# Re-ordered ScalarE and TensorE instruction streams for the pipelined group steps, with the residual matmul split out of the un-transpose

A Trainium2 kernel in raw Bass, reviewed for correctness before it was run.

## The reference

~~~python
import numpy as np
import jax
import jax.numpy as jnp
def _softmax(x, axis=-1):
    return jax.nn.softmax(x, axis=axis)
def _gelu(x):
    return jax.nn.gelu(x, approximate=True)
def _silu(x):
    return jax.nn.silu(x)
def _sigmoid(x):
    return jax.nn.sigmoid(x)
def _layernorm(x, axis=-1, eps=1e-05):
    m = jnp.mean(x, axis=axis, keepdims=True)
    v = jnp.var(x, axis=axis, keepdims=True)
    return (x - m) / jnp.sqrt(v + eps)
def _scatter_add(tgt, idx, src, axis=0):
    return tgt.at[idx].add(src)
def _segment_sum(src, seg, n):
    return jax.ops.segment_sum(src, seg, n)
kernel_name = 'mk_recurrent_d1_jaxref_r8_56b3d5'
def setup_inputs(seed: int=0):
    np.random.seed(seed)
    _w = jnp.asarray
    def _L0_attn_setup():
        import jax, jax.numpy as jnp
        import numpy as np
        B, L, H, U = (4, 512, 128, 128)
        key = jax.random.key(seed)
        k0, k1, k2, k3 = jax.random.split(key, 4)
        inputs = jax.random.normal(k0, (B, L, H), dtype=jnp.float32)
        W_rkv = jax.random.normal(k1, (H, 3 * U), dtype=jnp.float32) / np.sqrt(H)
        b_rkv = jnp.zeros((3 * U,), dtype=jnp.float32)
        W_o = jax.random.normal(k2, (U, H), dtype=jnp.float32) / np.sqrt(U)
        b_o = jnp.zeros((H,), dtype=jnp.float32)
        r_min, r_max = (0.9, 0.999)
        u = jax.random.uniform(k3, (U,), dtype=jnp.float32)
        nu_log = jnp.log(-0.5 * jnp.log(u * (r_max ** 2 - r_min ** 2) + r_min ** 2))
        gamma_log = jnp.zeros((U,), dtype=jnp.float32)
        return {'inputs': inputs, 'W_rkv': W_rkv, 'b_rkv': b_rkv, 'W_o': W_o, 'b_o': b_o, 'nu_log': nu_log, 'gamma_log': gamma_log}
    _L0_attn_in = _L0_attn_setup()
    def _L0_ffn_setup():
        import jax, jax.numpy as jnp
        import numpy as np
        BLOCK_SIZE = 32
        FP6_E2M3_MAX = 7.5
        def _build_fp6_e2m3_grid():
            vals = set()
            for bits in range(64):
                s = bits >> 5 & 1
                e = bits >> 3 & 3
                m = bits & 7
                v = m / 8.0 if e == 0 else (1.0 + m / 8.0) * 2.0 ** (e - 1)
                vals.add(-v if s else v)
            return np.array(sorted(vals), dtype=np.float32)
        _GRID = jnp.asarray(_build_fp6_e2m3_grid())
        def _nearest_on_grid(x, grid):
            idx = jnp.clip(jnp.searchsorted(grid, x), 0, grid.shape[0] - 1)
            idx_lo = jnp.maximum(idx - 1, 0)
            v_hi = grid[idx]
            v_lo = grid[idx_lo]
            return jnp.where(jnp.abs(x - v_lo) <= jnp.abs(x - v_hi), v_lo, v_hi)
        def _mx_quantize(t, eps=1e-30):
            rows, K = t.shape
            blocks = t.reshape(rows, K // BLOCK_SIZE, BLOCK_SIZE)
            scales = jnp.maximum(jnp.max(jnp.abs(blocks), axis=-1) / FP6_E2M3_MAX, eps)
            q = _nearest_on_grid(blocks / scales[..., None], _GRID)
            return (q, scales)
        key = jax.random.key(seed)
        k1, k2, k3 = jax.random.split(key, 3)
        x = jax.random.normal(k1, (8, 1024, 128), dtype=jnp.float32)
        weight = jax.random.normal(k2, (128, 128), dtype=jnp.float32) * 0.02
        bias = jax.random.normal(k3, (128,), dtype=jnp.float32) * 0.02
        return {'x': x, 'weight': weight, 'bias': bias}
    _L0_ffn_in = _L0_ffn_setup()
    _d = {'L0_attn_inputs': _L0_attn_in['inputs'], 'L0_attn_W_rkv': _L0_attn_in['W_rkv'], 'L0_attn_b_rkv': _L0_attn_in['b_rkv'], 'L0_attn_W_o': _L0_attn_in['W_o'], 'L0_attn_b_o': _L0_attn_in['b_o'], 'L0_attn_nu_log': _L0_attn_in['nu_log'], 'L0_attn_gamma_log': _L0_attn_in['gamma_log'], 'L0_ffn_weight': _L0_ffn_in['weight'], 'L0_ffn_bias': _L0_ffn_in['bias']}
    _x0 = _d['L0_attn_inputs']
    _d['L0_attn_inputs'] = jax.random.normal(jax.random.fold_in(jax.random.key(seed), 1), (16, 512, 128), dtype=_x0.dtype)
    del _x0
    return _d
def reference(L0_attn_inputs, L0_attn_W_rkv, L0_attn_b_rkv, L0_attn_W_o, L0_attn_b_o, L0_attn_nu_log, L0_attn_gamma_log, L0_ffn_weight, L0_ffn_bias):
    def _L0_attn_ref(inputs, W_rkv, b_rkv, W_o, b_o, nu_log, gamma_log):
        import jax, jax.numpy as jnp
        import numpy as np
        B, L, H, U = (4, 512, 128, 128)
        rkv = jnp.einsum('blh,hu->blu', inputs, W_rkv) + b_rkv
        r, k, v = jnp.split(rkv, 3, axis=-1)
        r = jax.nn.sigmoid(r)
        k = jnp.exp(k)
        kv = k * v
        u = jnp.concatenate([kv, k], axis=-1)
        nu = jnp.exp(jnp.concatenate([nu_log, nu_log]))
        gamma = jnp.exp(nu_log + gamma_log) - 1.0
        lam = jnp.exp(-nu)
        a = jnp.broadcast_to(lam, u.shape)
        def combine(c1, c2):
            a1, x1 = c1
            a2, x2 = c2
            return (a1 * a2, x1 * a2 + x2)
        _, y = jax.lax.associative_scan(combine, (a, u), axis=1)
        u1, u2 = jnp.split(y, 2, axis=-1)
        x = (u1 + gamma * kv) / (u2 + gamma * k + 1e-06) * r
        return jnp.einsum('blu,uh->blh', x, W_o) + b_o
    def _L0_ffn_ref(x, weight, bias):
        import jax, jax.numpy as jnp
        import numpy as np
        BLOCK_SIZE = 32
        FP6_E2M3_MAX = 7.5
        def _build_fp6_e2m3_grid():
            vals = set()
            for bits in range(64):
                s = bits >> 5 & 1
                e = bits >> 3 & 3
                m = bits & 7
                v = m / 8.0 if e == 0 else (1.0 + m / 8.0) * 2.0 ** (e - 1)
                vals.add(-v if s else v)
            return np.array(sorted(vals), dtype=np.float32)
        _GRID = jnp.asarray(_build_fp6_e2m3_grid())
        def _nearest_on_grid(x, grid):
            idx = jnp.clip(jnp.searchsorted(grid, x), 0, grid.shape[0] - 1)
            idx_lo = jnp.maximum(idx - 1, 0)
            v_hi = grid[idx]
            v_lo = grid[idx_lo]
            return jnp.where(jnp.abs(x - v_lo) <= jnp.abs(x - v_hi), v_lo, v_hi)
        def _mx_quantize(t, eps=1e-30):
            rows, K = t.shape
            blocks = t.reshape(rows, K // BLOCK_SIZE, BLOCK_SIZE)
            scales = jnp.maximum(jnp.max(jnp.abs(blocks), axis=-1) / FP6_E2M3_MAX, eps)
            q = _nearest_on_grid(blocks / scales[..., None], _GRID)
            return (q, scales)
        batch_shape = x.shape[:-1]
        in_features = x.shape[-1]
        x2 = x.astype(jnp.float32).reshape(-1, in_features)
        w2 = weight.astype(jnp.float32)
        xq, xs = _mx_quantize(x2)
        wq, ws = _mx_quantize(w2)
        xd = (xq * xs[..., None]).reshape(x2.shape)
        wd = (wq * ws[..., None]).reshape(w2.shape)
        out = xd @ wd.T + bias
        return out.reshape(*batch_shape, -1)
    x = L0_attn_inputs
    xn = _layernorm(x, axis=-1)
    s = _L0_attn_ref(xn, L0_attn_W_rkv, L0_attn_b_rkv, L0_attn_W_o, L0_attn_b_o, L0_attn_nu_log, L0_attn_gamma_log)
    g = _silu(_L0_ffn_ref(xn, L0_ffn_weight, L0_ffn_bias))
    x = x + s * g
    return x
_drawn_inputs = setup_inputs
def setup_inputs(seed=0):
    import zlib
    import numpy as np
    out = dict(_drawn_inputs(seed))
    spreads = {'L0_attn_b_rkv': (0.0, 0.8), 'L0_attn_b_o': (0.0, 0.647), 'L0_attn_gamma_log': (0.0, 2.0)}
    factors = {'L0_attn_W_rkv': 3.136, 'L0_attn_W_o': 3.097, 'L0_attn_nu_log': 64.0, 'L0_ffn_bias': 8.0}
    for name, (base, spread) in spreads.items():
        noise = np.random.default_rng([zlib.crc32(name.encode()), seed]).standard_normal(out[name].shape)
        drawn = base * np.exp(spread * noise) if base else spread * noise
        out[name] = jnp.asarray(drawn.astype(out[name].dtype))
    for name, factor in factors.items():
        out[name] = (out[name] * factor).astype(out[name].dtype)
    return out
~~~

## The kernel before

This version passed the check below.

~~~python
import concourse.bass as bass
from concourse import mybir
from contextlib import ExitStack
def build(nc, x_in, w_rkv, b_rkv, w_o, b_o, nu_log, gamma_log, w_ffn, b_ffn, out):
    f32, fp8 = mybir.dt.float32, mybir.dt.float8e4
    ALU, ACT, AX = mybir.AluOpType, mybir.ActivationFunctionType, mybir.AxisListType
    SEQS, L, D = x_in.shape
    P = 128
    TPP = L // P
    W = TPP * D
    GS = 4
    NG = SEQS // GS
    TILES = GS * TPP
    QB = 32
    BPS = W // QB
    BPW = D // QB
    FP6_MAX = 7.5
    EPS_LN, EPS_SCALE, EPS_DEN = 1e-5, 1e-30, 1e-6
    FP8_SHIFT = 64.0
    DEN_SCALE = 2.0 ** -32
    LN_EXP_SET, SILU_TANH_SET = 6, 18
    x_v = x_in.rearrange("s (p j) f -> p s (j f)", j=TPP)
    out_v = out.rearrange("s (p j) f -> p s (j f)", j=TPP)
    ctx = ExitStack()
    with ctx:
        def sb(name, shape, dt=f32):
            return ctx.enter_context(nc.sbuf_tensor(name, shape, dt))
        def ps(name):
            return ctx.enter_context(nc.psum_tensor(name, [P, W], f32))
        def sem(name):
            return ctx.enter_context(nc.semaphore(name))
        x_all = sb("x_all", [P, SEQS * W])
        xnT_all = sb("xnT_all", [P, SEQS * W])
        xdT_all = sb("xdT_all", [P, SEQS * W])
        stats = sb("stats", [P, TILES, 6])
        mean2 = sb("mean2", [P, TILES])
        negmean = sb("negmean", [P, TILES])
        mdiff = sb("mdiff", [P, TILES])
        m2 = sb("m2", [P, TILES])
        var = sb("var", [P, TILES])
        rstd = sb("rstd", [P, TILES])
        shift = sb("shift", [P, TILES])
        xn = sb("xn", [P, GS, W])
        absmax = sb("absmax", [P, GS * BPS])
        scale = sb("scale", [P, GS * BPS])
        iscale = sb("iscale", [P, GS * BPS])
        q = sb("q", [P, GS, W], fp8)
        xd = sb("xd", [P, GS, W])
        k = sb("k", [P, GS, W])
        kv = sb("kv", [P, GS, W])
        num = sb("num", [P, GS, W])
        den = sb("den", [P, GS, W])
        mixed = sb("mixed", [P, GS, W])
        recept = sb("recept", [P, GS, W])
        gate = sb("gate", [P, GS, W])
        wrkv_sb = sb("wrkv_sb", [P, 3 * D])
        wo_sb = sb("wo_sb", [P, D])
        wos_sb = sb("wos_sb", [P, D])
        wf_sb = sb("wf_sb", [P, D])
        wq = sb("wq", [P, D], fp8)
        wd = sb("wd", [P, D])
        wdT = sb("wdT", [P, D])
        wmax = sb("wmax", [P, BPW])
        wscale = sb("wscale", [P, BPW])
        wiscale = sb("wiscale", [P, BPW])
        ident = sb("ident", [P, P])
        cols = sb("cols", [P, 7])
        b_r, b_k, b_v, b_oc, b_f, nu, gl = (cols[:, c:c + 1] for c in range(7))
        half_br = sb("half_br", [P, 1])
        nu_gl = sb("nu_gl", [P, 1])
        exp_nu = sb("exp_nu", [P, 1])
        lam = sb("lam", [P, 1])
        gam1 = sb("gam1", [P, 1])
        gam = sb("gam", [P, 1])
        eps_ln_den = sb("eps_ln_den", [P, 1])
        minus_half = sb("minus_half", [P, TILES])
        turned_ps = [ps("turned_ps0"), ps("turned_ps1")]
        k_ps, v_ps = ps("k_ps"), ps("v_ps")
        r_ps, z_ps, s_ps, o_ps = ps("r_ps"), ps("z_ps"), ps("s_ps"), ps("o_ps")
        w_loaded = sem("w_loaded")
        cols_loaded = sem("cols_loaded")
        ident_zero = sem("ident_zero")
        ident_ready = sem("ident_ready")
        consts_ready = sem("consts_ready")
        nu_gl_ready = sem("nu_gl_ready")
        exps_ready = sem("exps_ready")
        wd_ready = sem("wd_ready")
        wdT_done = sem("wdT_done")
        wdT_ready = sem("wdT_ready")
        wos_ready = sem("wos_ready")
        wchain = sem("wchain")
        act_chain = sem("act_chain")
        x_first = [sem(f"x_first{s}") for s in range(GS)]
        x_loaded = sem("x_loaded")
        stored = sem("stored")
        stats_done = sem("stats_done")
        moments = sem("moments")
        var_ready = sem("var_ready")
        rstd_ready = sem("rstd_ready")
        shift_ready = sem("shift_ready")
        xn_ready = sem("xn_ready")
        absmax_ready = sem("absmax_ready")
        scale_ready = sem("scale_ready")
        iscale_ready = sem("iscale_ready")
        q_ready = sem("q_ready")
        xd_ready = sem("xd_ready")
        turned = sem("turned")
        turned_ready = sem("turned_ready")
        k_done = sem("k_done")
        v_done = sem("v_done")
        r_done = sem("r_done")
        z_done = sem("z_done")
        s_done = sem("s_done")
        o_done = sem("o_done")
        k_ready = sem("k_ready")
        kv_ready = sem("kv_ready")
        y2_ready = sem("y2_ready")
        y1_ready = sem("y1_ready")
        den_ready = sem("den_ready")
        num_ready = sem("num_ready")
        ln_ready = sem("ln_ready")
        inv_ready = sem("inv_ready")
        ratio_ready = sem("ratio_ready")
        recept_ready = sem("recept_ready")
        gate_ready = sem("gate_ready")
        mixed_ready = sem("mixed_ready")
        gated_ready = sem("gated_ready")
        result_ready = sem("result_ready")
        block = ctx.enter_context(nc.Block())
        def calls_before(g):
            return g + (GS - 1)
        def seq(g, s):
            return bass.ds(g * (GS * W) + s * W, W)
        def xn_turn(g, s):
            return g * (2 * GS) + (s + 1)
        def xd_turn(g, s):
            return g * (2 * GS) + (GS + s + 1)
        def positive(count):
            return type(count) is not int or count > 0
        late_recept, late_gate = xn, xd
        late_r = [r_ps, k_ps, r_ps, k_ps]
        late_z = [z_ps, v_ps, z_ps, v_ps]
        late_s = [turned_ps[0], s_ps, turned_ps[0], s_ps]
        late_o = [turned_ps[1], o_ps, turned_ps[1], o_ps]
        last_s = [s_ps, s_ps, turned_ps[0], s_ps]
        last_o = [o_ps, o_ps, turned_ps[1], o_ps]
        def blocks(ap):
            return ap.rearrange("p (b i) -> p b i", i=QB)
        def spread(ap):
            n = ap.shape[1]
            return ap.rearrange("p (b i) -> p b i", i=1).to_broadcast([P, n, QB])
        @block.sync
        def _(sp):
            for s in range(GS):
                sp.dma_start(x_all[:, s * W:(s + 1) * W], x_v[:, s, :]).then_inc(x_first[s], 16)
            sp.dma_start(wrkv_sb[:, :], w_rkv).then_inc(w_loaded, 16)
            sp.dma_start(wf_sb[:, :], w_ffn).then_inc(w_loaded, 16)
            sp.dma_start(wo_sb[:, :], w_o).then_inc(w_loaded, 16)
            for g in range(1, NG):
                sp.dma_start(x_all[:, g * GS * W:(g + 1) * GS * W].rearrange("p (s n) -> p s n", s=GS),
                             x_v[:, g * GS:(g + 1) * GS, :]).then_inc(x_loaded, 16)
                sp.wait_ge(x_loaded, g * 16)
            with sp.Fori(0, NG) as g:
                for s in range(GS):
                    sp.wait_ge(result_ready, g * GS + (s + 1))
                    sp.dma_start(out_v[:, bass.ds(g * GS + s, 1), :].rearrange("p s n -> p (s n)"),
                                 x_all[:, seq(g, s)]).then_inc(stored, 16)
            sp.wait_ge(stored, SEQS * 16)
        @block.gpsimd
        def _(pool):
            nc.gpsimd.memset(ident[:, :], 0.0).then_inc(ident_zero, 1)
            nc.gpsimd.memset(minus_half[:, :], -0.5).then_inc(ident_zero, 1)
            pool.wait_ge(ident_zero, 2)
            nc.gpsimd.affine_select(out=ident[:, :], in_=ident[:, :], compare_op=ALU.not_equal, fill=1.0, base=0,
                                    pattern=[[-1, P]], channel_multiplier=1).then_inc(ident_ready, 1)
            def inv_std(lo, hi, calls):
                pool.wait_ge(var_ready, calls + 1)
                nc.gpsimd.tensor_tensor(rstd[:, lo:hi], var[:, lo:hi], minus_half[:, lo:hi], ALU.pow)\
                    .then_inc(rstd_ready, 1)
                pool.wait_ge(rstd_ready, calls + 1)
                nc.gpsimd.tensor_tensor(shift[:, lo:hi], negmean[:, lo:hi], rstd[:, lo:hi], ALU.mult)\
                    .then_inc(shift_ready, 1)
            def dequantise(g):
                if type(g) is int and g == 0:
                    for s in range(GS):
                        pool.wait_ge(q_ready, s + 1)
                        nc.gpsimd.tensor_tensor(blocks(xd[:, s, :]), blocks(q[:, s, :]),
                                                spread(scale[:, s * BPS:(s + 1) * BPS]), ALU.mult)\
                            .then_inc(xd_ready, 1)
                    return
                pool.wait_ge(ident_ready, 1)
                pool.wait_ge(q_ready, calls_before(g) + 1)
                nc.gpsimd.tensor_tensor(blocks(xd[:, :, :].rearrange("p s n -> p (s n)")),
                                        blocks(q[:, :, :].rearrange("p s n -> p (s n)")),
                                        spread(scale[:, :]), ALU.mult).then_inc(xd_ready, 1)
            def ratio(g, s, first=False):
                n = g * GS + (s + 1)
                pool.wait_ge(inv_ready, n)
                pool.wait_ge(num_ready, n)
                if not first:
                    pool.wait_ge(s_done, n - GS)
                nc.gpsimd.tensor_tensor(mixed[:, s, :], num[:, s, :], den[:, s, :], ALU.mult).then_inc(ratio_ready, 1)
            def step(g, first=False, last=False):
                if not (first or last):
                    inv_std(0, TILES, calls_before(g + 1))
                if first:
                    pool.wait_ge(xn_ready, GS)
                    inv_std(0, TILES, calls_before(1))
                    dequantise(0)
                    ratio(0, 0, first)
                    ratio(0, 1, first)
                    ratio(0, 2, first)
                else:
                    ratio(g - 1, GS - 1)
                    for s in range(GS - 1):
                        ratio(g, s)
                if not last:
                    dequantise(g + 1)
            for s in range(GS):
                inv_std(s * TPP, (s + 1) * TPP, s)
            step(0, first=True)
            with pool.Fori(1, NG - 1) as g:
                step(g)
            step(NG - 1, last=True)
            ratio(NG - 1, GS - 1)
        @block.vector
        def _(dve):
            def statistics(g, lo, hi, calls):
                for j in range(lo, hi):
                    if type(g) is int and g == 0:
                        if j % TPP == 0:
                            dve.wait_ge(x_first[j // TPP], 16)
                    elif j == 0:
                        dve.wait_ge(x_loaded, g * 16)
                    ins = nc.vector.bn_stats(stats[:, j, :], x_all[:, bass.ds(g * (GS * W) + j * D, D)])
                ins.then_inc(stats_done, 1)
                dve.wait_ge(stats_done, calls + 1)
                even_mean, odd_mean = stats[:, lo:hi, 1], stats[:, lo:hi, 4]
                even_m2, odd_m2 = stats[:, lo:hi, 2], stats[:, lo:hi, 5]
                nc.vector.tensor_tensor(mdiff[:, lo:hi], even_mean, odd_mean, ALU.subtract).then_inc(moments, 1)
                nc.vector.tensor_tensor(m2[:, lo:hi], even_m2, odd_m2, ALU.add).then_inc(moments, 1)
                nc.vector.tensor_tensor(mean2[:, lo:hi], even_mean, odd_mean, ALU.add).then_inc(moments, 1)
                dve.wait_ge(moments, calls * 5 + 1)
                nc.vector.scalar_tensor_tensor(mdiff[:, lo:hi], mdiff[:, lo:hi], D / 4.0, mdiff[:, lo:hi],
                                               ALU.mult, ALU.mult).then_inc(moments, 1)
                dve.wait_ge(moments, calls * 5 + 3)
                nc.vector.tensor_scalar(negmean[:, lo:hi], mean2[:, lo:hi], -0.5, None, ALU.mult)
                dve.wait_ge(moments, calls * 5 + 4)
                nc.vector.tensor_tensor(m2[:, lo:hi], m2[:, lo:hi], mdiff[:, lo:hi], ALU.add).then_inc(moments, 1)
                dve.wait_ge(moments, calls * 5 + 5)
                nc.vector.tensor_scalar(var[:, lo:hi], m2[:, lo:hi], 1.0 / D, EPS_LN, ALU.mult, ALU.add)\
                    .then_inc(var_ready, 1)
            def block_maxima(g, s):
                dve.wait_ge(xn_ready, g * GS + (s + 1))
                nc.vector.tensor_reduce(absmax[:, s * BPS:(s + 1) * BPS], blocks(xn[:, s, :]), AX.X, ALU.max,
                                        apply_absolute_value=True).then_inc(absmax_ready, 1)
            def block_scales(g):
                dve.wait_ge(absmax_ready, (g + 1) * GS)
                nc.vector.tensor_scalar(scale[:, :], absmax[:, :], FP8_SHIFT / FP6_MAX, FP8_SHIFT * EPS_SCALE,
                                        ALU.mult, ALU.max).then_inc(scale_ready, 1)
            def inverse_scales(g):
                dve.wait_ge(scale_ready, g + 1)
                nc.vector.reciprocal(iscale[:, :], scale[:, :]).then_inc(iscale_ready, 1)
            def quantise(g):
                dve.wait_ge(x_first[0], 16)
                dve.wait_ge(iscale_ready, g + 1)
                for s in range(GS):
                    ins = nc.vector.tensor_tensor(blocks(q[:, s, :]), blocks(xn[:, s, :]),
                                                  spread(iscale[:, s * BPS:(s + 1) * BPS]), ALU.mult, saturate=False)
                    if s == GS - 1 or type(g) is int and g == 0:
                        ins.then_inc(q_ready, 1)
            def mix(g, s, first=False):
                n = g * GS + (s + 1)
                dve.wait_ge(k_ready, n)
                dve.wait_ge(v_done, n)
                if not first:
                    dve.wait_ge(ratio_ready, n - GS)
                nc.vector.scalar_tensor_tensor(kv[:, s, :], v_ps[:, :], b_v, k[:, s, :], ALU.add, ALU.mult)\
                    .then_inc(kv_ready, 1)
                nc.vector.tensor_tensor_scan(den[:, s, :], lam[:, 0:1].to_broadcast([P, W]), k[:, s, :], 0.0,
                                             ALU.mult, ALU.add).then_inc(y2_ready, 1)
                dve.wait_ge(kv_ready, n)
                nc.vector.tensor_tensor_scan(num[:, s, :], lam[:, 0:1].to_broadcast([P, W]), kv[:, s, :], 0.0,
                                             ALU.mult, ALU.add).then_inc(y1_ready, 1)
                dve.wait_ge(y2_ready, n)
                nc.vector.scalar_tensor_tensor(den[:, s, :], k[:, s, :], gam[:, 0:1], den[:, s, :],
                                               ALU.mult, ALU.add).then_inc(den_ready, 1)
                dve.wait_ge(y1_ready, n)
                nc.vector.scalar_tensor_tensor(num[:, s, :], kv[:, s, :], gam[:, 0:1], num[:, s, :],
                                               ALU.mult, ALU.add).then_inc(num_ready, 1)
            def receive(g, s, recept=recept):
                n = g * GS + (s + 1)
                dve.wait_ge(recept_ready, n)
                dve.wait_ge(ratio_ready, n)
                nc.vector.scalar_tensor_tensor(mixed[:, s, :], recept[:, s, :], 1.0, mixed[:, s, :], ALU.add, ALU.mult)\
                    .then_inc(mixed_ready, 1)
            def gating(g, s, s_ps=s_ps, gate=gate):
                n = g * GS + (s + 1)
                dve.wait_ge(gate_ready, n)
                dve.wait_ge(s_done, n)
                nc.vector.scalar_tensor_tensor(gate[:, s, :], s_ps[:, :], b_oc, gate[:, s, :], ALU.add, ALU.mult)\
                    .then_inc(gated_ready, 1)
            def first_step():
                mix(0, 0, first=True)
                dve.wait_ge(shift_ready, GS)
                statistics(1, 0, TILES, calls_before(1))
                block_maxima(0, 2)
                block_maxima(0, 3)
                block_scales(0)
                inverse_scales(0)
                quantise(0)
                mix(0, 1, first=True)
                mix(0, 2, first=True)
                block_maxima(1, 0)
                block_maxima(1, 1)
                mix(0, 3, first=True)
                block_maxima(1, 2)
                block_maxima(1, 3)
                block_scales(1)
                inverse_scales(1)
                quantise(1)
            def step(g):
                statistics(g + 1, 0, TILES, calls_before(g + 1))
                receive(g - 1, 0)
                mix(g, 0)
                gating(g - 1, 0)
                receive(g - 1, 1)
                mix(g, 1)
                gating(g - 1, 1)
                receive(g - 1, 2)
                mix(g, 2)
                gating(g - 1, 2)
                receive(g - 1, 3)
                block_maxima(g + 1, 0)
                block_maxima(g + 1, 1)
                mix(g, 3)
                gating(g - 1, 3)
                block_maxima(g + 1, 2)
                block_maxima(g + 1, 3)
                block_scales(g + 1)
                inverse_scales(g + 1)
                quantise(g + 1)
            def last_step(g):
                mix(g, 0)
                mix(g, 1)
                receive(g - 1, 0)
                receive(g - 1, 1)
                mix(g, 2)
                gating(g - 1, 0)
                receive(g - 1, 2)
                mix(g, 3)
                gating(g - 1, 1)
                receive(g - 1, 3)
                gating(g - 1, 2, last_s[2])
                gating(g - 1, 3)
                receive(g, 0, late_recept)
                receive(g, 1, late_recept)
                gating(g, 0, late_s[0], late_gate)
                receive(g, 2, late_recept)
                gating(g, 1, late_s[1], late_gate)
                receive(g, 3, late_recept)
                gating(g, 2, late_s[2], late_gate)
                gating(g, 3, late_s[3], late_gate)
            for s in range(GS):
                statistics(0, s * TPP, (s + 1) * TPP, s)
            nc.vector.memset(eps_ln_den[:, :], EPS_DEN * DEN_SCALE).then_inc(consts_ready, 1)
            dve.wait_ge(cols_loaded, 5 * 16)
            nc.vector.tensor_tensor(nu_gl[:, :], nu, gl, ALU.add).then_inc(nu_gl_ready, 1)
            nc.vector.tensor_scalar(half_br[:, :], b_r, 0.5, None, ALU.mult).then_inc(consts_ready, 1)
            block_maxima(0, 0)
            block_maxima(0, 1)
            dve.wait_ge(exps_ready, 1)
            nc.vector.tensor_scalar(gam[:, :], gam1[:, :], -1.0, None, ALU.add).then_inc(consts_ready, 1)
            dve.wait_ge(w_loaded, 3 * 16)
            nc.vector.tensor_scalar(wos_sb[:, :], wo_sb[:, :], 0.5 * DEN_SCALE, None, ALU.mult)\
                .then_inc(wos_ready, 1)
            nc.vector.tensor_reduce(wmax[:, :], blocks(wf_sb[:, :]), AX.X, ALU.max, apply_absolute_value=True)\
                .then_inc(wchain, 1)
            dve.wait_ge(wchain, 1)
            nc.vector.tensor_scalar(wscale[:, :], wmax[:, :], FP8_SHIFT / FP6_MAX, FP8_SHIFT * EPS_SCALE,
                                    ALU.mult, ALU.max).then_inc(wchain, 1)
            dve.wait_ge(wchain, 2)
            nc.vector.reciprocal(wiscale[:, :], wscale[:, :]).then_inc(wchain, 1)
            dve.wait_ge(wchain, 3)
            nc.vector.tensor_tensor(blocks(wq[:, :]), blocks(wf_sb[:, :]), spread(wiscale[:, :]), ALU.mult, saturate=False)\
                .then_inc(wchain, 1)
            dve.wait_ge(wchain, 4)
            nc.vector.tensor_tensor(blocks(wd[:, :]), blocks(wq[:, :]), spread(wscale[:, :]), ALU.mult)\
                .then_inc(wd_ready, 1)
            dve.wait_ge(exps_ready, 2)
            dve.wait_ge(consts_ready, 3)
            first_step()
            with dve.Fori(1, NG - 1) as g:
                step(g)
            last_step(NG - 1)
        @block.scalar
        def _(act):
            def load_set(n):
                act.add_instruction(mybir.InstLoadActFuncSet(
                    name=nc.get_next_instruction_name(), engine=mybir.EngineType.Activation, act_func_set_id=n,
                    ins=[], outs=[]))
            load_set(LN_EXP_SET)
            for dst, src in ((nu, nu_log), (gl, gamma_log), (b_oc, b_o), (b_f, b_ffn)):
                act.dma_start(dst, src.rearrange("(p a) -> p a", a=1)).then_inc(cols_loaded, 16)
            with nc.allow_non_contiguous_dma(reason="three columns of 128"):
                act.dma_start(cols[:, 0:3], b_rkv.rearrange("(c p) -> p c", p=P)).then_inc(cols_loaded, 16)
            def normalise(g, s):
                act.wait_ge(shift_ready, s + 1 if type(g) is int and g == 0 else calls_before(g) + 1)
                for j in range(TPP):
                    t = s * TPP + j
                    ins = nc.scalar.activation(xn[:, s, j * D:(j + 1) * D],
                                               x_all[:, bass.ds(g * (GS * W) + t * D, D)], ACT.Identity,
                                               bias=shift[:, t:t + 1], scale=rstd[:, t:t + 1])
                ins.then_inc(xn_ready, 1)
            def copy_xnT(g, s):
                act.wait_ge(turned, xn_turn(g, s))
                nc.scalar.activation(xnT_all[:, seq(g, s)], turned_ps[s % 2][:, :], ACT.Copy).then_inc(turned_ready, 1)
            def copy_xdT(g, s):
                act.wait_ge(turned, xd_turn(g, s))
                nc.scalar.activation(xdT_all[:, seq(g, s)], turned_ps[s % 2][:, :], ACT.Copy).then_inc(turned_ready, 1)
            def keys(g, s):
                act.wait_ge(k_done, g * GS + (s + 1))
                nc.scalar.activation(k[:, s, :], k_ps[:, :], ACT.Exp, bias=b_k).then_inc(k_ready, 1)
            def reciprocal(g, s):
                n = g * GS + (s + 1)
                act.wait_ge(den_ready, n)
                nc.scalar.activation(den[:, s, :], den[:, s, :], ACT.Ln, bias=eps_ln_den[:, 0:1], scale=DEN_SCALE)\
                    .then_inc(ln_ready, 1)
                act.wait_ge(ln_ready, n)
                nc.scalar.activation(den[:, s, :], den[:, s, :], ACT.Exp, scale=-1.0).then_inc(inv_ready, 1)
            def receptance(g, s, r_ps=r_ps, recept=recept):
                act.wait_ge(r_done, g * GS + (s + 1))
                nc.scalar.activation(recept[:, s, :], r_ps[:, :], ACT.Tanh, bias=half_br[:, 0:1], scale=0.5)\
                    .then_inc(recept_ready, 1)
            def gates(g, s, z_ps=z_ps, gate=gate):
                act.wait_ge(z_done, g * GS + (s + 1))
                nc.scalar.activation(gate[:, s, :], z_ps[:, :], ACT.Silu, bias=b_f).then_inc(gate_ready, 1)
            def result(g, s, o_ps=o_ps):
                act.wait_ge(o_done, g * GS + (s + 1))
                nc.scalar.activation(x_all[:, seq(g, s)], o_ps[:, :], ACT.Copy).then_inc(result_ready, 1)
            def step(g, first=False):
                if not first:
                    load_set(SILU_TANH_SET)
                    for s in range(GS):
                        receptance(g - 1, s)
                        gates(g - 1, s)
                    load_set(LN_EXP_SET)
                if first:
                    keys(g, 2)
                    reciprocal(g, 0)
                    keys(g, 3)
                    copy_xdT(g, 0)
                    copy_xdT(g, 1)
                    normalise(g + 1, 0)
                    copy_xdT(g, 2)
                    copy_xdT(g, 3)
                    normalise(g + 1, 1)
                    reciprocal(g, 1)
                else:
                    keys(g, 2)
                    reciprocal(g - 1, 3)
                    copy_xdT(g, 0)
                    reciprocal(g, 0)
                    result(g - 1, 0)
                    copy_xdT(g, 1)
                    normalise(g + 1, 0)
                    copy_xdT(g, 2)
                    normalise(g + 1, 1)
                    copy_xdT(g, 3)
                    result(g - 1, 1)
                    keys(g, 3)
                    reciprocal(g, 1)
                normalise(g + 1, 2)
                copy_xnT(g + 1, 0)
                normalise(g + 1, 3)
                copy_xnT(g + 1, 1)
                if not first:
                    result(g - 1, 2)
                copy_xnT(g + 1, 2)
                keys(g + 1, 0)
                copy_xnT(g + 1, 3)
                reciprocal(g, 2)
                if not first:
                    result(g - 1, 3)
                keys(g + 1, 1)
            def last_step(g):
                keys(g, 2)
                reciprocal(g - 1, 3)
                keys(g, 3)
                load_set(SILU_TANH_SET)
                for s in range(GS):
                    if s < 3:
                        receptance(g - 1, s)
                        gates(g - 1, s)
                    copy_xdT(g, s)
                load_set(LN_EXP_SET)
                reciprocal(g, 0)
                reciprocal(g, 1)
                result(g - 1, 0)
                reciprocal(g, 2)
                reciprocal(g, 3)
                load_set(SILU_TANH_SET)
                receptance(g - 1, 3)
                gates(g - 1, 3)
                result(g - 1, 1)
                receptance(g, 0, late_r[0], late_recept)
                gates(g, 0, late_z[0], late_gate)
                receptance(g, 1, late_r[1], late_recept)
                result(g - 1, 2, last_o[2])
                gates(g, 1, late_z[1], late_gate)
                receptance(g, 2, late_r[2], late_recept)
                result(g - 1, 3)
                receptance(g, 3, late_r[3], late_recept)
                gates(g, 2, late_z[2], late_gate)
                gates(g, 3, late_z[3], late_gate)
                for s in range(GS):
                    result(g, s, late_o[s])
            normalise(0, 0)
            normalise(0, 1)
            copy_xnT(0, 0)
            act.wait_ge(nu_gl_ready, 1)
            nc.scalar.activation(gam1[:, :], nu_gl[:, :], ACT.Exp).then_inc(exps_ready, 1)
            nc.scalar.activation(exp_nu[:, :], nu, ACT.Exp).then_inc(act_chain, 1)
            act.wait_ge(act_chain, 1)
            nc.scalar.activation(lam[:, :], exp_nu[:, :], ACT.Exp, scale=-1.0).then_inc(exps_ready, 1)
            act.wait_ge(consts_ready, 2)
            normalise(0, 2)
            copy_xnT(0, 1)
            keys(0, 0)
            normalise(0, 3)
            copy_xnT(0, 2)
            keys(0, 1)
            copy_xnT(0, 3)
            act.wait_ge(wdT_done, 1)
            nc.scalar.activation(wdT[:, :], o_ps[:, 0:D], ACT.Copy).then_inc(wdT_ready, 1)
            step(0, first=True)
            with act.Fori(1, NG - 1) as g:
                step(g)
            last_step(NG - 1)
        @block.tensor
        def _(pe):
            def in_time(bank):
                return bank[:, :].rearrange("f (p j) -> f p j", j=TPP)
            def transpose(source, s, turn):
                if positive(turn - 2):
                    pe.wait_ge(turned_ready, turn - 2)
                for j in range(TPP):
                    ins = nc.tensor.transpose(in_time(turned_ps[s % 2])[:, :, j], source[:, s, j * D:(j + 1) * D],
                                              ident[:, :])
                ins.then_inc(turned, 1)
            def transpose_xn(g, s):
                pe.wait_ge(xn_ready, g * GS + (s + 1))
                transpose(xn, s, xn_turn(g, s))
            def transpose_xd(g, s):
                pe.wait_ge(xd_ready, s + 1 if type(g) is int and g == 0 else calls_before(g) + 1)
                transpose(xd, s, xd_turn(g, s))
            def keys(g, s):
                n = g * GS + (s + 1)
                pe.wait_ge(turned_ready, xn_turn(g, s))
                if positive(n - 1):
                    pe.wait_ge(k_ready, n - 1)
                nc.tensor.matmul(k_ps[:, :], wrkv_sb[:, D:2 * D], xnT_all[:, seq(g, s)], start=True, stop=True)\
                    .then_inc(k_done, 1)
            def values(g, s):
                n = g * GS + (s + 1)
                pe.wait_ge(turned_ready, xn_turn(g, s))
                if positive(n - 1):
                    pe.wait_ge(kv_ready, n - 1)
                nc.tensor.matmul(v_ps[:, :], wrkv_sb[:, 2 * D:3 * D], xnT_all[:, seq(g, s)], start=True, stop=True)\
                    .then_inc(v_done, 1)
            def previous(g, s):
                return s > 0 or type(g) is int and g > 0
            def receptance(g, s, r_ps=r_ps, back=1):
                n = g * GS + (s + 1)
                if back and previous(g, s):
                    pe.wait_ge(recept_ready, n - back)
                nc.tensor.matmul(r_ps[:, :], wrkv_sb[:, 0:D], xnT_all[:, seq(g, s)], start=True, stop=True)\
                    .then_inc(r_done, 1)
            def ffn(g, s, z_ps=z_ps, back=1):
                n = g * GS + (s + 1)
                pe.wait_ge(turned_ready, xd_turn(g, s))
                if back and previous(g, s):
                    pe.wait_ge(gate_ready, n - back)
                nc.tensor.matmul(z_ps[:, :], wdT[:, :], xdT_all[:, seq(g, s)], start=True, stop=True)\
                    .then_inc(z_done, 1)
            def gates_in(g, s):
                receptance(g, s)
                ffn(g, s)
            def project(g, s, s_ps=s_ps, back=1):
                n = g * GS + (s + 1)
                pe.wait_ge(mixed_ready, n)
                if previous(g, s):
                    pe.wait_ge(gated_ready, n - back)
                nc.tensor.matmul(s_ps[:, :], wos_sb[:, :], mixed[:, s, :], start=True, stop=True).then_inc(s_done, 1)
            def untranspose(g, s, o_ps=o_ps, gate=gate, back=1):
                n = g * GS + (s + 1)
                pe.wait_ge(gated_ready, n)
                if previous(g, s):
                    pe.wait_ge(result_ready, n - back)
                nc.tensor.matmul(o_ps[:, :], ident[:, :], x_all[:, seq(g, s)], start=True, stop=False)
                for j in range(TPP):
                    ins = nc.tensor.matmul(o_ps[:, j * D:(j + 1) * D],
                                           gate[:, s, :].rearrange("f (p j) -> f p j", j=TPP)[:, :, j], ident[:, :],
                                           start=False, stop=j == TPP - 1)
                ins.then_inc(o_done, 1)
            def step(g, first=False):
                if not first:
                    gates_in(g - 1, 0)
                    gates_in(g - 1, 1)
                    gates_in(g - 1, 2)
                    project(g - 1, 0)
                values(g, 1)
                if not first:
                    gates_in(g - 1, 3)
                keys(g, 2)
                if first:
                    keys(g, 3)
                transpose_xd(g, 0)
                if not first:
                    untranspose(g - 1, 0)
                    project(g - 1, 1)
                transpose_xd(g, 1)
                values(g, 2)
                transpose_xd(g, 2)
                transpose_xd(g, 3)
                if not first:
                    untranspose(g - 1, 1)
                    keys(g, 3)
                    project(g - 1, 2)
                values(g, 3)
                transpose_xn(g + 1, 0)
                transpose_xn(g + 1, 1)
                if not first:
                    untranspose(g - 1, 2)
                    project(g - 1, 3)
                keys(g + 1, 0)
                transpose_xn(g + 1, 2)
                transpose_xn(g + 1, 3)
                values(g + 1, 0)
                if not first:
                    untranspose(g - 1, 3)
                keys(g + 1, 1)
            def late_gates_in(g, s):
                if s == 1:
                    pe.wait_ge(k_ready, SEQS)
                    pe.wait_ge(kv_ready, SEQS)
                back = (1, None, 2, 2)[s]
                receptance(g, s, late_r[s], back)
                ffn(g, s, late_z[s], back)
            def last_step(g):
                keys(g, 2)
                values(g, 1)
                keys(g, 3)
                gates_in(g - 1, 0)
                transpose_xd(g, 0)
                values(g, 2)
                gates_in(g - 1, 1)
                transpose_xd(g, 1)
                project(g - 1, 0)
                gates_in(g - 1, 2)
                transpose_xd(g, 2)
                values(g, 3)
                gates_in(g - 1, 3)
                transpose_xd(g, 3)
                project(g - 1, 1)
                untranspose(g - 1, 0)
                late_gates_in(g, 0)
                pe.wait_ge(turned_ready, xd_turn(g, GS - 1))
                project(g - 1, 2, last_s[2], back=2)
                untranspose(g - 1, 1)
                project(g - 1, 3, back=2)
                late_gates_in(g, 1)
                untranspose(g - 1, 2, last_o[2], back=2)
                untranspose(g - 1, 3, back=2)
                late_gates_in(g, 2)
                project(g, 0, late_s[0], back=2)
                late_gates_in(g, 3)
                project(g, 1, late_s[1], back=2)
                untranspose(g, 0, late_o[0], late_gate, back=2)
                project(g, 2, late_s[2], back=2)
                untranspose(g, 1, late_o[1], late_gate, back=2)
                project(g, 3, late_s[3], back=2)
                untranspose(g, 2, late_o[2], late_gate, back=2)
                untranspose(g, 3, late_o[3], late_gate, back=2)
            pe.wait_ge(ident_ready, 1)
            pe.wait_ge(w_loaded, 3 * 16)
            transpose_xn(0, 0)
            keys(0, 0)
            transpose_xn(0, 1)
            values(0, 0)
            transpose_xn(0, 2)
            keys(0, 1)
            transpose_xn(0, 3)
            pe.wait_ge(wd_ready, 1)
            nc.tensor.transpose(o_ps[:, 0:D], wd[:, :], ident[:, :]).then_inc(wdT_done, 1)
            pe.wait_ge(wos_ready, 1)
            pe.wait_ge(wdT_ready, 1)
            step(0, first=True)
            with pe.Fori(1, NG - 1) as g:
                step(g)
            last_step(NG - 1)
_INS = ["L0_attn_inputs", "L0_attn_W_rkv", "L0_attn_b_rkv", "L0_attn_W_o", "L0_attn_b_o", "L0_attn_nu_log",
        "L0_attn_gamma_log", "L0_ffn_weight", "L0_ffn_bias"]
_OUTS = [((16, 512, 128), "float32")]
def kernel(**inputs):
    import numpy as _np
    import concourse.bacc as _bacc
    from concourse import mybir as _mybir
    from concourse.bass_utils import run_bass_kernel_spmd as _run
    nc = _bacc.Bacc("TRN2", target_bir_lowering=False, num_devices=1)
    arrays, args = {}, []
    for name in _INS:
        a = _np.ascontiguousarray(inputs[name])
        arrays[f"in_{name}_dram"] = a
        args.append(nc.dram_tensor(f"in_{name}_dram", a.shape, _mybir.dt.from_np(a.dtype), kind="ExternalInput").ap())
    for i, (shape, dtype) in enumerate(_OUTS):
        dt = _mybir.dt.from_np(_np.dtype(dtype))
        args.append(nc.dram_tensor(f"out_{i}_dram", shape, dt, kind="ExternalOutput").ap())
    build(nc, *args)
    r = _run(nc, [arrays], core_ids=[0])
    got = tuple(r.results[0][f"out_{i}_dram"] for i in range(len(_OUTS)))
    return got[0]
~~~

## The change

The change re-schedules the ScalarE and TensorE programs so that fewer instructions sit waiting behind a slower neighbour. The first group gets its own `first_step`. In the steady step the `copy_xdT` evacuations are interleaved with the tanh and silu calls, and in the last step all four gate pairs of the previous group run under one table load. The identity matmul that brings `x` into the output bank becomes `residual`, issued ahead of the gated product, so that `untranspose` only has to wait for `gated_ready`.

~~~diff
--- before.py
+++ after.py
@@ -437,82 +437,92 @@
                 nc.scalar.activation(gate[:, s, :], z_ps[:, :], ACT.Silu, bias=b_f).then_inc(gate_ready, 1)
             def result(g, s, o_ps=o_ps):
                 act.wait_ge(o_done, g * GS + (s + 1))
                 nc.scalar.activation(x_all[:, seq(g, s)], o_ps[:, :], ACT.Copy).then_inc(result_ready, 1)
-            def step(g, first=False):
-                if not first:
-                    load_set(SILU_TANH_SET)
-                    for s in range(GS):
-                        receptance(g - 1, s)
-                        gates(g - 1, s)
-                    load_set(LN_EXP_SET)
-                if first:
-                    keys(g, 2)
-                    reciprocal(g, 0)
-                    keys(g, 3)
-                    copy_xdT(g, 0)
-                    copy_xdT(g, 1)
-                    normalise(g + 1, 0)
-                    copy_xdT(g, 2)
-                    copy_xdT(g, 3)
-                    normalise(g + 1, 1)
-                    reciprocal(g, 1)
-                else:
-                    keys(g, 2)
-                    reciprocal(g - 1, 3)
-                    copy_xdT(g, 0)
-                    reciprocal(g, 0)
-                    result(g - 1, 0)
-                    copy_xdT(g, 1)
-                    normalise(g + 1, 0)
-                    copy_xdT(g, 2)
-                    normalise(g + 1, 1)
-                    copy_xdT(g, 3)
-                    result(g - 1, 1)
-                    keys(g, 3)
-                    reciprocal(g, 1)
+            def first_step():
+                keys(0, 2)
+                reciprocal(0, 0)
+                keys(0, 3)
+                copy_xdT(0, 0)
+                copy_xdT(0, 1)
+                normalise(1, 0)
+                copy_xdT(0, 2)
+                copy_xdT(0, 3)
+                normalise(1, 1)
+                reciprocal(0, 1)
+                normalise(1, 2)
+                copy_xnT(1, 0)
+                normalise(1, 3)
+                copy_xnT(1, 1)
+                copy_xnT(1, 2)
+                keys(1, 0)
+                copy_xnT(1, 3)
+                reciprocal(0, 2)
+                keys(1, 1)
+            def step(g):
+                load_set(SILU_TANH_SET)
+                receptance(g - 1, 0)
+                gates(g - 1, 0)
+                receptance(g - 1, 1)
+                gates(g - 1, 1)
+                receptance(g - 1, 2)
+                copy_xdT(g, 0)
+                gates(g - 1, 2)
+                copy_xdT(g, 1)
+                receptance(g - 1, 3)
+                copy_xdT(g, 2)
+                gates(g - 1, 3)
+                copy_xdT(g, 3)
+                load_set(LN_EXP_SET)
+                keys(g, 2)
+                reciprocal(g - 1, 3)
+                reciprocal(g, 0)
+                normalise(g + 1, 0)
+                result(g - 1, 0)
+                normalise(g + 1, 1)
+                keys(g, 3)
+                reciprocal(g, 1)
+                result(g - 1, 1)
                 normalise(g + 1, 2)
                 copy_xnT(g + 1, 0)
                 normalise(g + 1, 3)
                 copy_xnT(g + 1, 1)
-                if not first:
-                    result(g - 1, 2)
+                result(g - 1, 2)
+                reciprocal(g, 2)
                 copy_xnT(g + 1, 2)
                 keys(g + 1, 0)
                 copy_xnT(g + 1, 3)
-                reciprocal(g, 2)
-                if not first:
-                    result(g - 1, 3)
+                result(g - 1, 3)
                 keys(g + 1, 1)
             def last_step(g):
                 keys(g, 2)
                 reciprocal(g - 1, 3)
                 keys(g, 3)
                 load_set(SILU_TANH_SET)
                 for s in range(GS):
-                    if s < 3:
-                        receptance(g - 1, s)
-                        gates(g - 1, s)
-                    copy_xdT(g, s)
+                    receptance(g - 1, s)
+                    gates(g - 1, s)
                 load_set(LN_EXP_SET)
                 reciprocal(g, 0)
+                copy_xdT(g, 0)
+                copy_xdT(g, 1)
                 reciprocal(g, 1)
+                copy_xdT(g, 2)
+                copy_xdT(g, 3)
+                reciprocal(g, 2)
                 result(g - 1, 0)
-                reciprocal(g, 2)
                 reciprocal(g, 3)
                 load_set(SILU_TANH_SET)
-                receptance(g - 1, 3)
-                gates(g - 1, 3)
-                result(g - 1, 1)
                 receptance(g, 0, late_r[0], late_recept)
                 gates(g, 0, late_z[0], late_gate)
                 receptance(g, 1, late_r[1], late_recept)
-                result(g - 1, 2, last_o[2])
+                result(g - 1, 1)
                 gates(g, 1, late_z[1], late_gate)
                 receptance(g, 2, late_r[2], late_recept)
+                result(g - 1, 2, last_o[2])
+                gates(g, 2, late_z[2], late_gate)
+                receptance(g, 3, late_r[3], late_recept)
                 result(g - 1, 3)
-                receptance(g, 3, late_r[3], late_recept)
-                gates(g, 2, late_z[2], late_gate)
                 gates(g, 3, late_z[3], late_gate)
                 for s in range(GS):
                     result(g, s, late_o[s])
             normalise(0, 0)
@@ -532,9 +542,9 @@
             keys(0, 1)
             copy_xnT(0, 3)
             act.wait_ge(wdT_done, 1)
             nc.scalar.activation(wdT[:, :], o_ps[:, 0:D], ACT.Copy).then_inc(wdT_ready, 1)
-            step(0, first=True)
+            first_step()
             with act.Fori(1, NG - 1) as g:
                 step(g)
             last_step(NG - 1)
         @block.tensor
@@ -591,55 +601,69 @@
                 pe.wait_ge(mixed_ready, n)
                 if previous(g, s):
                     pe.wait_ge(gated_ready, n - back)
                 nc.tensor.matmul(s_ps[:, :], wos_sb[:, :], mixed[:, s, :], start=True, stop=True).then_inc(s_done, 1)
-            def untranspose(g, s, o_ps=o_ps, gate=gate, back=1):
-                n = g * GS + (s + 1)
-                pe.wait_ge(gated_ready, n)
+            def residual(g, s, o_ps=o_ps, back=1):
+                n = g * GS + (s + 1)
                 if previous(g, s):
                     pe.wait_ge(result_ready, n - back)
                 nc.tensor.matmul(o_ps[:, :], ident[:, :], x_all[:, seq(g, s)], start=True, stop=False)
+            def untranspose(g, s, o_ps=o_ps, gate=gate):
+                pe.wait_ge(gated_ready, g * GS + (s + 1))
                 for j in range(TPP):
                     ins = nc.tensor.matmul(o_ps[:, j * D:(j + 1) * D],
                                            gate[:, s, :].rearrange("f (p j) -> f p j", j=TPP)[:, :, j], ident[:, :],
                                            start=False, stop=j == TPP - 1)
                 ins.then_inc(o_done, 1)
-            def step(g, first=False):
-                if not first:
-                    gates_in(g - 1, 0)
-                    gates_in(g - 1, 1)
-                    gates_in(g - 1, 2)
-                    project(g - 1, 0)
+            def first_step():
+                values(0, 1)
+                keys(0, 2)
+                keys(0, 3)
+                transpose_xd(0, 0)
+                transpose_xd(0, 1)
+                values(0, 2)
+                transpose_xd(0, 2)
+                transpose_xd(0, 3)
+                values(0, 3)
+                transpose_xn(1, 0)
+                transpose_xn(1, 1)
+                keys(1, 0)
+                transpose_xn(1, 2)
+                transpose_xn(1, 3)
+                values(1, 0)
+                keys(1, 1)
+            def step(g):
+                gates_in(g - 1, 0)
+                keys(g, 2)
+                gates_in(g - 1, 1)
+                residual(g - 1, 0)
+                gates_in(g - 1, 2)
+                transpose_xd(g, 0)
+                project(g - 1, 0)
+                transpose_xd(g, 1)
                 values(g, 1)
-                if not first:
-                    gates_in(g - 1, 3)
-                keys(g, 2)
-                if first:
-                    keys(g, 3)
-                transpose_xd(g, 0)
-                if not first:
-                    untranspose(g - 1, 0)
-                    project(g - 1, 1)
-                transpose_xd(g, 1)
-                values(g, 2)
+                gates_in(g - 1, 3)
                 transpose_xd(g, 2)
                 transpose_xd(g, 3)
-                if not first:
-                    untranspose(g - 1, 1)
-                    keys(g, 3)
-                    project(g - 1, 2)
+                project(g - 1, 1)
+                untranspose(g - 1, 0)
+                values(g, 2)
+                keys(g, 3)
+                project(g - 1, 2)
+                residual(g - 1, 1)
+                untranspose(g - 1, 1)
                 values(g, 3)
                 transpose_xn(g + 1, 0)
                 transpose_xn(g + 1, 1)
-                if not first:
-                    untranspose(g - 1, 2)
-                    project(g - 1, 3)
+                project(g - 1, 3)
+                residual(g - 1, 2)
+                untranspose(g - 1, 2)
+                transpose_xn(g + 1, 2)
                 keys(g + 1, 0)
-                transpose_xn(g + 1, 2)
                 transpose_xn(g + 1, 3)
+                residual(g - 1, 3)
+                untranspose(g - 1, 3)
                 values(g + 1, 0)
-                if not first:
-                    untranspose(g - 1, 3)
                 keys(g + 1, 1)
             def late_gates_in(g, s):
                 if s == 1:
                     pe.wait_ge(k_ready, SEQS)
@@ -649,40 +673,48 @@
                 ffn(g, s, late_z[s], back)
             def last_step(g):
                 keys(g, 2)
                 values(g, 1)
+                gates_in(g - 1, 0)
                 keys(g, 3)
-                gates_in(g - 1, 0)
+                gates_in(g - 1, 1)
+                values(g, 2)
+                gates_in(g - 1, 2)
+                project(g - 1, 0)
                 transpose_xd(g, 0)
-                values(g, 2)
-                gates_in(g - 1, 1)
                 transpose_xd(g, 1)
-                project(g - 1, 0)
-                gates_in(g - 1, 2)
+                gates_in(g - 1, 3)
+                values(g, 3)
                 transpose_xd(g, 2)
-                values(g, 3)
-                gates_in(g - 1, 3)
                 transpose_xd(g, 3)
+                residual(g - 1, 0)
                 project(g - 1, 1)
                 untranspose(g - 1, 0)
                 late_gates_in(g, 0)
+                residual(g - 1, 1)
                 pe.wait_ge(turned_ready, xd_turn(g, GS - 1))
                 project(g - 1, 2, last_s[2], back=2)
                 untranspose(g - 1, 1)
+                late_gates_in(g, 1)
                 project(g - 1, 3, back=2)
-                late_gates_in(g, 1)
-                untranspose(g - 1, 2, last_o[2], back=2)
-                untranspose(g - 1, 3, back=2)
+                residual(g - 1, 2, last_o[2], back=2)
+                untranspose(g - 1, 2, last_o[2])
+                residual(g - 1, 3, back=2)
+                untranspose(g - 1, 3)
+                project(g, 0, late_s[0], back=2)
                 late_gates_in(g, 2)
-                project(g, 0, late_s[0], back=2)
+                project(g, 1, late_s[1], back=2)
+                residual(g, 0, late_o[0], back=2)
+                untranspose(g, 0, late_o[0], late_gate)
                 late_gates_in(g, 3)
-                project(g, 1, late_s[1], back=2)
-                untranspose(g, 0, late_o[0], late_gate, back=2)
                 project(g, 2, late_s[2], back=2)
-                untranspose(g, 1, late_o[1], late_gate, back=2)
+                residual(g, 1, late_o[1], back=2)
+                untranspose(g, 1, late_o[1], late_gate)
                 project(g, 3, late_s[3], back=2)
-                untranspose(g, 2, late_o[2], late_gate, back=2)
-                untranspose(g, 3, late_o[3], late_gate, back=2)
+                residual(g, 2, late_o[2], back=2)
+                untranspose(g, 2, late_o[2], late_gate)
+                residual(g, 3, late_o[3], back=2)
+                untranspose(g, 3, late_o[3], late_gate)
             pe.wait_ge(ident_ready, 1)
             pe.wait_ge(w_loaded, 3 * 16)
             transpose_xn(0, 0)
             keys(0, 0)
@@ -694,9 +726,9 @@
             pe.wait_ge(wd_ready, 1)
             nc.tensor.transpose(o_ps[:, 0:D], wd[:, :], ident[:, :]).then_inc(wdT_done, 1)
             pe.wait_ge(wos_ready, 1)
             pe.wait_ge(wdT_ready, 1)
-            step(0, first=True)
+            first_step()
             with pe.Fori(1, NG - 1) as g:
                 step(g)
             last_step(NG - 1)
 _INS = ["L0_attn_inputs", "L0_attn_W_rkv", "L0_attn_b_rkv", "L0_attn_W_o", "L0_attn_b_o", "L0_attn_nu_log",
~~~

## The check

The check is the build for the chip, then a run in the instruction-level simulator with its race detector on. The run must end, and the outputs must be finite and agree with the reference within bounds. The ways it can end:

A. it passes
B. a data race: two accesses to the same memory (SBUF, PSUM or DRAM) that nothing orders, a PSUM bank conflict among them
C. a semaphore race: a wait that different increments can meet, or an increment or clear that is not ordered with a wait and can change what the wait sees
D. deadlock or hang: instructions wait on each other for ever, whether the build finds the cycle, the simulator stops, or the run times out
E. NaN or inf turns up in an output or on the way
F. wrong values: finite, but they differ from the reference by more than the check allows
G. a read of memory that was never written or still holds another tile's data, or an access out of bounds
H. the build refuses the kernel: no space, an operand or instruction that the hardware rules do not allow, or a check of the builder such as low-precision accumulation
I. the chip stops the program with an error

## The review, before the run

VectorE, GpSimd and SP are untouched, so the question is whether the new ScalarE and TensorE orders still fit them. Write n(g,s) = 4g+s+1.

**Output bank, the riskiest place.** `residual` opens a group with `start=True, stop=False`, and `untranspose` closes it many instructions later. Everything issued in between goes to the other seven PSUM tensors. Each tensor is [128, 512] fp32, one full bank, so no other `start` clears these bits.

Inside the loop, `residual(g - 1, 0)` has no wait of its own, because `previous` is false for a register g with s = 0. The last reader of `o_ps` is `result(g-2, 3)`, near the end of the ScalarE step before. TensorE has already passed `keys(g, 2)`, which waits `k_ready` ≥ n(g,1), raised after that result. It has also passed `gates_in(g - 1, 1)`, which waits `recept_ready` ≥ n(g-1,0), raised later still. The write is ordered. The old code relied on the same ScalarE program order.

For s ≥ 1 the wait is `result_ready` ≥ n-1, on the same bank. `residual` no longer follows `gated_ready`, but it reads only `x_all` and `ident`. The `x_all` load is ordered through statistics, normalise and the transposes.

**Steady-step deadlock.** These are the new cross edges.
- `copy_xdT(g,0)` sits between `receptance(g-1,2)` and `gates(g-1,2)`. It needs `dequantise(g)`, which ends the previous Pool step and depends on nothing in this step.
- `gates_in(g-1,3)` needs `gates(g-1,2)`, hence `copy_xdT(g,0)`, whose transpose is issued earlier on TensorE.
- `residual(g-1,1)` needs `result(g-1,0)`. That needs `untranspose(g-1,0)`, issued earlier, plus `reciprocal(g,0)` and `normalise(g+1,0)`, both reachable.
- `residual(g-1,2)` needs `result(g-1,1)`, behind `keys(g,3)` and `reciprocal(g,1)`. Both TensorE producers are earlier.
- - `keys(g+1,1)` needs `k_ready` n(g+1,0), behind `reciprocal(g,2)`, whose `mix(g,2)` needs `values(g,2)` and `keys(g,2)`.

No cycle was found.

**Transposes.** TensorE issues xd(g,0..3) and then xn(g+1,0..3), and ScalarE copies in that order. The `turn - 2` wait still guards each bank.

**SBUF reuse.**
- `k[:, s]`: each `keys` follows the `reciprocal` of the same slot one group back, which waited `den_ready`.
- - `xn`: inside the loop, `normalise(g+1)` follows `shift_ready`, which Pool raises after `dequantise(g)`.
- `xd`: `dequantise(g+1)` follows `normalise(g+1,3)`, now behind all four `copy_xdT(g, ·)`.
- `gate` and `recept`: rewritten only after the previous group's `result`.

**Last step (g = 3).**
- `residual(2,1)` needs `result_ready` 9. ScalarE reaches that through `copy_xdT(3,3)` and `reciprocal(3,2)`. The latter needs `mix(3,2)`, which needs `values(3,2)`, already issued.
- `residual(2,3)` needs 10, that is `result(2,1)`, behind `receptance(3,1)`. TensorE issues `late_gates_in(g, 1)` and `untranspose(2,1)` before it.
- `residual(3,0)` needs 11, behind `receptance(3,2)`, which `late_gates_in(g, 2)` feeds earlier.
- `residual(3,1)` needs 12, behind `receptance(3,3)`, fed earlier by `late_gates_in(g, 3)`.
- `turned_ps[0]`: transposes until `turned_ready` 32, then `project(2,2)`, `(3,0)` after `gated_ready` 11, `(3,2)` after 13.
- `turned_ps[1]`: `residual(2,2)`, then `(3,0)` after `result_ready` 11, `(3,2)` after 13.
- `o_ps`: thresholds 8, 9, 10, 12 and 14 each name its previous reader. `s_ps` uses 8, 9, 10, 12 and 14 of `gated_ready` likewise.
- `xn` and `xd` reused as `late_recept` and `late_gate`: first written after `copy_xdT(3,3)`.

**Counts and tables.** Each increment stream stays in n order. Ln and Exp run only under `LN_EXP_SET`, Tanh and Silu only under `SILU_TANH_SET`; Copy already ran under both. `first_step` on both engines matches the old `first=True` path instruction for instruction. Every `untranspose` call has dropped `back`. Arithmetic and accumulation order are unchanged.

The least trusted place is the wait-free `residual(g - 1, 0)`; the `k_ready` and `recept_ready` waits ahead of it close it.

A 92%, B 3%, C 1%, D 2%, E 0.3%, F 0.7%, G 0.4%, H 0.4%, I 0.2%.

Forecast: A

## The result

The version passed the check.

## Why

The shown evidence is two passes: the version before, and this one. No run with a part left out is shown, so every broken variant below is reasoned from the code and not run. Write n(g,s) = 4g+s+1.

**The split output group.** `residual` opens the accumulation in a bank with `start=True, stop=False`, and `untranspose` adds with `start=False`. In the steady step, gate matmuls, transposes, `project` and `values` can run between the two. All of those write other PSUM tensors, and each tensor is a whole 2 KiB bank. The PSUM page says a first matmul clears the written-bits over its whole bank, so a neighbour's first matmul in `o_ps` between the two would have lost the residual: replaced where the neighbour writes, and overwritten by `untranspose` in any other column. In the last step each pair names the same bank, for example `residual(g - 1, 2, last_o[2], back=2)` and `untranspose(g - 1, 2, last_o[2])`. Dropping `last_o[2]` from one of them would have added into the wrong bank.

**The wait-free `residual(g - 1, 0)`.** In the loop, `previous` is false for a register `g` at s = 0. On trip g = 2 the last reader of `o_ps` is `result(0, 3)`. TensorE first passes `keys(g, 2)`, whose `k_ready` wait is for n(g,1). ScalarE raises that after the result, because `step` ends with `result(g - 1, 3)` and then `keys(g + 1, 1)`. The `recept_ready` wait inside `gates_in(g - 1, 1)` is later still. On trip g = 1 there is no earlier result: `o_ps` held the turned weights, and `pe.wait_ge(wdT_ready, 1)` before `first_step()` covers their reader. At the head of the TensorE step, the `recept_ready` wait in `gates_in(g - 1, 1)` would not yet have been passed. In the last step g is an int, so `residual(2, 0)` waits for `result_ready` 8.

**The two streams had to move together.** ScalarE now runs `copy_xdT(g, 0)` before `gates(g - 1, 2)`. TensorE runs `transpose_xd(g, 0)` before `gates_in(g - 1, 3)`, whose `ffn` waits for that gate. In the old TensorE order `gates_in(g - 1, 3)` came first. Beside the new ScalarE order it would have waited for a gate that sits behind a copy of a transpose not yet issued: a deadlock.

The last step has the mirror case. ScalarE now runs all four gate pairs before `copy_xdT(g, 0)`, and `transpose_xd(g, 2)` waits for that copy through `turned_ready`. So `gates_in(g - 1, 3)` must precede it on TensorE, and it does. The old order had it after.

**The earlier `result_ready` waits.** `residual(g - 1, 1)` waits for `result(g - 1, 0)`. `untranspose(g - 1, 0)` is issued earlier, and `reciprocal(g, 0)` and `normalise(g + 1, 0)` depend on nothing behind the residual. In the last step the thresholds of `residual(2, 1)` and of `residual(2, 3)` onward, 9, 10, 11, 12, 13 and 14, name the last reader of each bank. The 9 of `residual(2, 2)` does not: `turned_ps[1]` was last read by `copy_xdT(3, 3)`, which `pe.wait_ge(turned_ready, xd_turn(g, GS - 1))` covers. The gate matmuls that ScalarE needs before those results are all issued first: `late_gates_in(g, 2)` stands before `residual(g, 0, late_o[0], back=2)`.

**Buffers in SBUF.** `k`, `xn`, `xd`, `gate` and `recept` are still rewritten behind a completion of the last reader. For example, `reciprocal(g - 1, 3)` precedes `keys(g, 3)`, which reuses the slot.

**Numerics.** No formula changed, and the order of matmuls within each output bank is the same. Tanh and Silu stay under `SILU_TANH_SET`, Ln and Exp under `LN_EXP_SET`.

The evidence does not settle which of the waits are needed, nor whether the new order is faster.

## On a chip

No chip run is shown. The ScalarE page says a function absent from the active table set gives a wrong result with no fault. So the hand-placed loads of sets 6 and 18, and the copies now run under the second in the steady step, remain to be confirmed on a chip.

## The review in hindsight

The forecast was right. The deciding steps were following each new wait to a producer issued earlier, and closing the wait-free `residual(g - 1, 0)` through `keys(g, 2)` and `gates_in(g - 1, 1)`. The edge from `gates_in(g - 1, 3)` to `copy_xdT(g, 0)` is where a mismatch between the two streams would have shown, and the review worked it.

There are at least two gaps. "The last reader of `o_ps` is `result(g-2, 3)`" does not hold on the first trip, g = 1, where no such result exists. The bank then held the turned weights, and `pe.wait_ge(wdT_ready, 1)` closes it. The last-step list also leaves out the edge from `transpose_xd(g, 2)` through `copy_xdT(g, 0)` to `gates_in(g - 1, 3)`, whose order was reversed by this change. Both are safe by the code, so neither changed the outcome.

## What to carry to other kernels

When two engines' in-order streams are re-ordered together, check each moved wait against the new order of the other engine, because either stream alone may have been safe only with its old partner. When an accumulation group is split into an opener and a later closer, check that both name the same bank, that nothing else starts a group there in between, and that the reuse wait moved to the opener. For an access with no wait of its own, trace the first loop trip separately, since the bank's earlier user may be set-up code.
